# A change to a kernel

A Trainium2 kernel in raw Bass. Each change is traced through the code before it is run; then its result is given, and at the end why.

## The inputs

From the reference program:

~~~python
kernel_name = 'mk_decoder_postln_d1_seqx_r4_c6f8db'
~~~

The reference program's inputs, by name, type and shape:

~~~text
x: float32 [1, 2048, 256]
ctx_1024: float32 [1, 1601, 256]
L0_attn_Wq: float32 [256, 1024]
L0_attn_Wkv: float32 [256, 2048]
L0_attn_Wout: float32 [1024, 256]
L0_attn_b_out: float32 [256]
L0_attn_pos_emb: float32 [64, 64]
L0_xattn_Wq: float32 [256, 256]
L0_xattn_bq: float32 [256]
L0_xattn_Wk: float32 [256, 256]
L0_xattn_bk: float32 [256]
L0_xattn_Wv: float32 [256, 256]
L0_xattn_bv: float32 [256]
L0_xattn_Wo: float32 [256, 256]
L0_xattn_bo: float32 [256]
L0_ffn_U1: float32 [256, 64]
L0_ffn_V1: float32 [64, 1024]
L0_ffn_b1: float32 [1024]
L0_ffn_U2: float32 [1024, 64]
L0_ffn_V2: float32 [64, 256]
L0_ffn_b2: float32 [256]
~~~

## The kernel

This version passes the check below. Parts that the changes do not touch are left out, as marked.

~~~python
import concourse.bass as bass
from concourse import mybir
from contextlib import ExitStack
F32 = mybir.dt.float32
F32R = mybir.dt.float32r
I16 = mybir.dt.int16
I32 = mybir.dt.int32
ALU = mybir.AluOpType
ACT = mybir.ActivationFunctionType
AX = mybir.AxisListType
N, D = 2048, 256
H, C, T = 16, 64, 64
P = 128
NT = N // P
DC = D // P
BANK = 512
PAIRS = NT // 2
G = H * PAIRS
STEP = N // PAIRS
W = 176
# ... lines 21 to 31 stand in the diff
WINDOW0, WINDOW1 = 3, 6
FIRST = 4
LASTP = G - PAIRS
LASTV = G - NT
M = 1601
MT = (M + P - 1) // P
# ... lines 38 to 40 left out
def wait_apart(eng, sem, value, waited):
    eng.wait_ge(sem, value)
    eng.sem_inc(waited, 1)
def slots_before(g, late):
    if late:
        return SLOTS0 + SLOTS * LASTP + LATE_SLOTS * (g - LASTP)
    return SLOTS0 + SLOTS * g
class Slots:
    def __init__(self):
        self.last = [0, 1, 2, 3]
# ... lines 51 to 55 left out
def early_parts(A):
    flat = A["xT"][:, :, :].rearrange("p c n -> p (c n)")
# ... lines 58 to 62 left out
def load_early(eng, A, loaded):
    c, parts = A["ctx_1024"][0], early_parts(A)
    eng.dma_start(parts["cx"][:, 0:MT - 1, :],
                  c[0:(MT - 1) * P, :].rearrange("(t p) d -> p t d", p=P)).then_inc(loaded, 16)
    eng.dma_start(parts["cx"][0:MR, MT - 1, :], c[(MT - 1) * P:M, :]).then_inc(loaded, 16)
    eng.dma_start(parts["Wk2"], A["L0_xattn_Wk"].rearrange("(c p) n -> p c n", p=P)).then_inc(loaded, 16)
    for k in range(DC):
        eng.dma_start(parts["bk"][:, k:k + 1],
# ... lines 71 to 77 stand in the diff
        def pb(name, shape, dt=F32):
            return ctx.enter_context(nc.psum_tensor(name, shape, dt))
        def sem(name):
            return ctx.enter_context(nc.semaphore(name))
        xT = A["xT"]
        xv = sb("xv", [P, DC, P])
# ... lines 84 to 91 left out
        sums = sb("sums", [P, 2, 2])
        rowsum = sb("rowsum", [P, 2])
        q_far = sb("q_far", [P, P])
        k_near = sb("k_near", [C, 2, W + T])
        q_now = sb("q_now", [P, 2 * P])
        probs = sb("probs", [P, 2, N])
        probsT = sb("probsT", [P, 2, NT, P])
        table = sb("table", [P, T])
        tanh = sb("tanh", [P, 2, W])
        passed = sb("passed", [P, 2, W])
        near_table_in = sb("near_table_in", [P, 2, W])
        behind = sb("behind", [P, 2, W])
        cut = sb("cut", [P, 2, W])
        rnd = sb("rnd", [P, 2, W])
        frac = cut
        dist = sb("dist", [P, 2, W], I16)
        even = sb("even", [P, 2, W], I16)
        mask = sb("mask", [P, BITS, 2, W], I16)
        z = sb("z", [P, 2, 2, W])
# ... lines 111 to 117 stand in the diff
        mx = sb("mx", [P, 2, 4])
        nbias = sb("nbias", [P, 2])
        rsum = sb("rsum", [P, 2])
        Sc = pb("Sc", [P, 4 * BANK])
        rings = pb("rings", [P, 2, BANK])
# ... lines 123 to 126 left out
        near_win = rings[:, :, 0:W]
        near_E = rings[:, :, W:W + T]
        x_in = [sem(f"x_in{j}") for j in range(NT // 4)]
        pos_in = sem("pos_in")
        w_in = sem("w_in")
        xv_in = sem("xv_in")
        far_in = sem("far_in")
# ... lines 134 to 140 stand in the diff
        near_full = sem("near_full")
        near_out = sem("near_out")
        bank_full = sem("bank_full")
        exp_done = sem("exp_done")
        out_full = sem("out_full")
# ... lines 146 to 150 left out
        summed = sem("summed")
        dve_unit = sem("dve_unit")
        bias_ready = sem("bias_ready")
        rsum_done = sem("rsum_done")
        scanned = sem("scanned")
        shifted = sem("shifted")
        step_in = sem("step_in")
        rounded = sem("rounded")
        dist_in = sem("dist_in")
        z_in = sem("z_in")
        prod_done = sem("prod_done")
        corr_done = sem("corr_done")
        block = ctx.enter_context(nc.Block())
        UNIT = 3
        def queries(h, odd, block, unit=None):
            half = slice(0, C) if odd else slice(C, P)
            if unit is None:
                return qk[half, h % 2, int(odd), bass.ds(block // 2 * STEP, STEP)]
# ... lines 169 to 177 stand in the diff
            for j in range(NT // 4):
                sp.dma_start(xs[:, 4 * j:4 * j + 4, :],
                             x[0, 4 * j * P:4 * (j + 1) * P, :].rearrange("(t p) d -> p t d", p=P))\
                    .then_inc(x_in[j], 16)
            for half in range(2):
                sp.dma_start(cut[half * C:(half + 1) * C, 0, 0:T], pos[:, :]).then_inc(pos_in, 16)
            def load_far(g, odd):
                h, t = g // PAIRS, g % PAIRS
                for i in range(2):
                    rows = slice(0, C) if i else slice(C, P)
                    sp.dma_start(q_far[rows, :], queries(h, odd, t, i)).then_inc(far_in, 16)
            def load_near(h):
                sp.dma_start(k_near[:, h % 2, 0:W], qk[C:P, h % 2, 1, HALF - W:HALF]).then_inc(k_near_in, 16)
# ... lines 191 to 194 left out
            def weights(h, values=True):
                for part in range(2):
                    sp.dma_start(wqk[:, :, part * 2 * C:part * 2 * C + C],
                                 Wq[:, bass.ds(h * C, C)].rearrange("(c p) n -> p c n", p=P)).then_inc(w_in, 16)
                sp.dma_start(wqk[:, :, C:2 * C],
                             Wkv[:, bass.ds(h * C, C)].rearrange("(c p) n -> p c n", p=P)).then_inc(w_in, 16)
                if values:
                    sp.dma_start(wv[:, :, :],
                                 Wkv[:, bass.ds((h + 1) // 2 * 2 * C + H * C, 2 * C)]
                                 .rearrange("(c p) n -> p c n", p=P)).then_inc(w_in, 16)
            def load_tile(g):
                sp.dma_start(xv[:, :, :], xT[:, :, bass.ds((g % NT) * P, P)]).then_inc(xv_in, 16)
# ... lines 207 to 222 left out
            def body(g, odd, late=False, first=False, tile=True, far=True, head=False, near=False):
                base = slots_before(g, late)
                if far:
                    wait_apart(sp, near_full, g + 2, waited)
                    wait_apart(sp, slot_out, 8 + 2 * PAIRS if first else base - 4, waited)
# ... lines 228 to 234 left out
                wait_apart(sp, bank_full, g * 4 + 4, waited)
# ... lines 236 to 247 left out
            with sp.Fori(1, LASTV // PAIRS - 1) as h:
                body(h * PAIRS, False, head=True)
                body(h * PAIRS + 1, True, near=True)
                with sp.Fori(2, PAIRS, 2) as t:
# ... lines 252 to 256 left out
            with sp.Fori(LASTV - PAIRS + 2, LASTV, 2) as g:
# ... lines 258 to 262 left out
            with sp.Fori(LASTV + 2, LASTP, 2) as g:
                body(g, False, tile=False)
                body(g + 1, True, tile=False)
            sp.wait_ge(slot_full, slots_before(LASTP - 1, False) + Slots().values + 1)
            load_early(sp, A, A["ctx_in"])
            body(LASTP, False, late=True, tile=False, head=True)
            body(LASTP + 1, True, late=True, tile=False)
            with sp.Fori(LASTP + 2, G - 2, 2) as g:
                body(g, False, late=True, tile=False)
                body(g + 1, True, late=True, tile=False)
            body(G - 2, False, late=True, tile=False, far=False)
        @block.gpsimd
        def _(pool):
            nc.gpsimd.memset(fold[:, :], 0.0).then_inc(consts, 1)
            nc.gpsimd.memset(near_table_in[:, :, :], 0.0).then_inc(consts, 1)
            for half in range(2):
                pool.wait_ge(consts, 2 + half)
                nc.gpsimd.affine_select(out=fold[:, :], in_=fold[:, :], compare_op=ALU.not_equal, fill=1.0,
                                        base=-half * C, pattern=[[-1, C]], channel_multiplier=1).then_inc(consts, 1)
            pool.wait_ge(consts, 4)
            for odd in range(2):
                of_q, of_k = (slice(0, C), slice(C, P)) if odd else (slice(C, P), slice(0, C))
                nc.gpsimd.memset(qk_scale[of_q, odd:odd + 1], C ** -0.5).then_inc(consts, 1)
                nc.gpsimd.memset(qk_scale[of_k, odd:odd + 1], 1.0).then_inc(consts, 1)
            def start_table(c):
                pool.wait_ge(near_out, c * 2 + 2)
                if not (isinstance(c, int) and c == 0):
                    wait_apart(pool, corr_done, c, waited)
                nc.gpsimd.tensor_copy(z[:, 0, :, :], near_table_in[:, :, :]).then_inc(z_in, 1)
            def products(c):
# ... lines 293 to 304 stand in the diff
                act.wait_ge(slot_full, s + 1)
                nc.scalar.activation(xT[:, s % 2, s // 2 * BANK:(s // 2 + 1) * BANK], ring[s % 2][:, :],
                                     ACT.Copy).then_inc(slot_out, 1)
            act.wait_ge(consts, 8)
            act.wait_ge(dve_consts, 5)
            def project(s, odd, base, k, alone=False):
                h, b = s // PAIRS, (s + 7) % PAIRS
                act.wait_ge(slot_full, base + k + 1)
                nc.scalar.activation(qk[:, h % 2, int(odd), bass.ds(b // 2 * STEP, STEP)], ring[k % 2][:, 0:STEP],
                                     ACT.Copy, scale=qk_scale[:, int(odd):int(odd) + 1])\
                    .then_inc(slot_out, 2 if alone else 1)
            def first_values(s, base):
                act.wait_ge(slot_full, base + 2)
                nc.scalar.activation(V[:, 0:2, bass.ds(s * 2, 2), 0:C].rearrange("p e t c -> p t e c"),
                                     ring[1][:, 0:4 * C].rearrange("p (t e c) -> p t e c", c=C, e=2),
                                     ACT.Copy).then_inc(slot_out, 1)
            def values(g, base, k):
                act.wait_ge(slot_full, base + k + 1)
                nc.scalar.activation(V[:, bass.ds((g // NT + 1) % 2 * 2, 2), g % NT, 0:C],
                                     ring[k % 2][:, 0:2 * C].rearrange("p (e c) -> p e c", c=C),
                                     ACT.Copy).then_inc(slot_out, 1)
            def near_tanh(c):
                act.wait_ge(near_full, c + 1)
                nc.scalar.activation(tanh[:, :, :],
                                     near_win, ACT.Tanh, scale=-0.5).then_inc(near_out, 1)
# ... lines 330 to 336 stand in the diff
                                     bias=bias_rnd[:, :]).then_inc(rounded, 1)
            def distances(c):
                act.wait_ge(rounded, c + 1)
                nc.scalar.activation(dist[:, :, :], rnd[:, :, :], ACT.Identity, scale=2.0,
                                     bias=bias_dist[:, :]).then_inc(dist_in, 1)
            def near_table(c, first=False):
                if not first:
                    wait_apart(act, z_in, c, waited)
                nc.scalar.activation(near_table_in[:, :, W - T:W], near_E, ACT.Copy).then_inc(near_out, 1)
            for s in range(PAIRS):
                project(s, s % 2 == 0, 8 + s * 2, 0)
                first_values(s, 8 + s * 2)
                if s == WINDOW0:
                    near_tanh(0)
                    near_table(0, first=True)
# ... lines 352 to 365 left out
            def scale(g, u):
                h, t = g // PAIRS, g % PAIRS
                if u == 0:
                    act.wait_ge(rsum_done, g + 1)
                    wait_apart(act, turned, g + 1, waited)
                nc.scalar.activation(attn[:, t * 2 + u, bass.ds(h * C, C)], turns[:, u * C:(u + 1) * C], ACT.Copy,
                                     scale=rsum[:, u:u + 1]).then_inc(scaled, 1)
# ... lines 373 to 376 left out
            def exp_half(g, u, half):
                if half == 0:
                    act.wait_ge(bias_ready, g * 2 + u + 1)
                cols = slice(half * 2 * BANK, (half + 1) * 2 * BANK)
                nc.scalar.activation(probs[:, u, cols], Sc[:, cols], ACT.Exp, bias=nbias[:, u:u + 1],
                                     accum_out=sums[:, u, half:half + 1]).then_inc(exp_done, 1)
# ... lines 383 to 429 left out
        def _(pe):
# ... lines 431 to 461 left out
            def window(c, par):
                pe.wait_ge(far_in, c * 32 + 32)
                for i in range(2):
                    rows = slice(0, C) if i else slice(C, P)
                    keys = k_near[:, par, :] if i else qk[C:P, par, 1, HALF - W:QK]
                    last = nc.tensor.matmul(rings[:, i, 0:W + T], q_far[rows, :], keys,
                                            start=True, stop=True)
                last.then_inc(near_full, 1)
# ... lines 470 to 484 left out
            def logits(par, u, half):
                cols = slice(half * BANK, (half + 1) * BANK)
# ... lines 487 to 491 left out
                last.then_inc(bank_full, 1)
# ... lines 493 to 499 left out
            def outputs(g, base, slots, empty=True):
# ... lines 501 to 503 left out
                for t in range(NT):
                    if t % 4 == 0:
                        pe.wait_ge(slot_out, base + slots[t // 4] + 1)
                    half = t % 2 * C
# ... lines 508 to 518 left out
            def body(g, odd, par, late=False, first=False, proj=True, val=True, far=True, far_par=None,
# ... lines 520 to 525 left out
                if not first:
                    wait_apart(pe, exp_done, g * 4 - 1, waited)
                logits(par, 0, 0)
                if not first:
                    wait_apart(pe, exp_done, g * 4, waited)
# ... lines 531 to 537 left out
                if far:
                    wait_apart(pe, slot_out, base + at.now[0], waited)
                    window(g + 2, par if far_par is None else far_par)
                wait_apart(pe, exp_done, g * 4 + 1, waited)
                logits(par, 1, 0)
                wait_apart(pe, exp_done, g * 4 + 2, waited)
# ... lines 544 to 548 left out
                if not first:
# ... lines 550 to 555 left out
            def head(at, par, start=0, **kw):
# ... lines 557 to 559 left out
                with pe.Fori(2, PAIRS - 2, 2) as t:
                    body(at + t, False, par, **kw)
                    body(at + t + 1, True, par, **kw)
                if "late" in kw:
# ... lines 564 to 566 left out
            body(0, False, 0, first=True)
# ... lines 568 to 572 left out
            head(LASTP, 1, late=True, proj=False, val=False)
            body(G - 2, False, 1, late=True, proj=False, val=False, far=False)
            body(G - 1, True, 1, late=True, proj=False, val=False, far=False)
            base, at = slots_before(G, True), Slots()
            pe.wait_ge(exp_done, 4 * G)
            for n in range(4):
                transposes(1, base, at.last, n)
            outputs(G - 1, base, at.last)
            turns_of(G - 1)
# ... lines 582 to 588 stand in the diff
            dve.wait_ge(dve_consts, 5)
            dve.wait_ge(pos_in, 32)
            nc.vector.tensor_scalar(table[:, :], posx[:, ::-1], cut[:, 0, T - 1:T], float(C) ** 0.5,
                                    ALU.subtract, ALU.mult).then_inc(tabled, 1)
            dve.wait_ge(tabled, 1)
            for par in range(2):
# ... lines 595 to 630 stand in the diff
            def slopes(c):
                after(c, "shift 1")
                nc.vector.tensor_tensor(z[:, 1, :, 1:W], z[:, 0, :, 1:W], z[:, 0, :, 0:W - 1],
                                        ALU.subtract).then_inc(shifted, 1)
            def last_shift(c):
# ... lines 636 to 718 stand in the diff
                body(g)
            with dve.Fori(LASTP, G - 2) as g:
# ... lines 721 to 731 stand in the diff
        def pb(name, shape, dt=F32):
            return ctx.enter_context(nc.psum_tensor("all_" + name, shape, dt))
        def sem(name):
            return ctx.enter_context(nc.semaphore("all_" + name))
        satrow = sb("satrow", [P, 1])
        satone = sb("satone", [1, 1])
        flag = sb("flag", [1, 1], I32)
        xT = sb("xT", [P, DC, N])
# ... lines 740 to 743 left out
        qT = sb("qT", [C, N])
        kT = sb("kT", [C, N])
        V = sb("V", [P, NT, VW])
        q_now = sb("q_now", [C, P])
        posx = sb("posx", [C, T])
        table = sb("table", [C, T])
        etab = sb("etab", [P, T])
        slope = sb("slope", [P, T])
        probs = sb("probs", [P, N])
        rem = sb("rem", [P, N])
        piece = sb("piece", [P, N])
        enc = sb("enc", [P, N])
        ones = sb("ones", [P, N])
        probsT = sb("probsT", [P, NT, P])
        nbias = sb("nbias", [P, 1])
        rsum = sb("rsum", [P, 1])
        Sc = pb("Sc", [P, 4 * BANK])
# ... lines 761 to 764 left out
        sat_done = sem("sat_done")
        sat_turned = sem("sat_turned")
        flag_ready = sem("flag_ready")
# ... lines 768 to 782 left out
        exp_done = sem("exp_done")
        out_full = sem("out_full")
        rsum_done = sem("rsum_done")
# ... lines 786 to 792 left out
        def needed(eng):
            eng.wait_ge(flag_ready, 1)
            return eng.value_load(flag[0:1, 0:1], min_val=0, max_val=1)
        @block.sync
        def _(sp):
            with sp.If(needed(sp) > 0):
# ... lines 799 to 806 left out
                with sp.Fori(0, H) as h:
# ... lines 808 to 811 left out
                    for s in range(PAIRS):
                        wait_apart(sp, slot_full, h * HEAD + (X_SLOTS + 2 * (N // BANK) + s), waited)
                        sp.dma_start(xv[:, :, :], xT[:, :, s * 2 * P:(s + 1) * 2 * P]).then_inc(xv_in, 16)
        @block.scalar
        def _(act):
            with act.If(needed(act) > 0):
# ... lines 818 to 821 left out
                for s in range(X_SLOTS):
                    half, c = s // 4, s % 4 // 2
                    at = half * N // 2 + s % 2 * BANK
                    empty(s, s % 2, xT[:, c, at:at + BANK], ring[s % 2][:, :])
                with act.Fori(0, H) as h:
                    base = h * HEAD + X_SLOTS
                    for b in range(N // BANK):
                        empty(base + b, b % 2, qT[:, b * BANK:(b + 1) * BANK], ring[b % 2][0:C, :],
                              scale=C ** -0.5)
# ... lines 831 to 835 left out
                    with act.Fori(0, NT) as t:
                        u = h * NT + t
                        act.wait_ge(slot_out, h * HEAD + t * 4 + (X_SLOTS + PROJ))
                        nc.scalar.activation(q_now[:, :], qT[:, bass.ds(t * P, P)], ACT.Copy).then_inc(q_ready, 1)
                        act.wait_ge(logits_full, u + 1)
                        nc.scalar.activation(probs[:, :], Sc[:, :], ACT.Tanh, scale=0.5).then_inc(tanh_done, 1)
                        nc.scalar.activation(etab[:, :], tab[:, 0:T], ACT.Copy).then_inc(etab_done, 1)
                        act.wait_ge(bias_ready, u + 1)
                        nc.scalar.activation(probs[:, :], enc[:, :], ACT.Exp, bias=nbias[:, 0:1])\
                            .then_inc(exp_done, 1)
# ... lines 846 to 849 left out
        def _(pe):
            pe.wait_ge(sat_done, 1)
            nc.tensor.transpose(out[0:1, 0:P], satrow[:, 0:1], ident[:, :]).then_inc(sat_turned, 1)
            with pe.If(needed(pe) > 0):
                for s in range(X_SLOTS):
                    half, c = s // 4, s % 4 // 2
                    pe.wait_ge(x_in, 16 * half + 16)
# ... lines 857 to 864 left out
                with pe.Fori(0, H) as h:
                    base = h * HEAD + X_SLOTS
                    wait_apart(pe, w_in, h * 48 + 48, waited)
                    for n in range(2 * (N // BANK)):
# ... lines 869 to 884 left out
                    with pe.Fori(0, NT) as t:
                        u = h * NT + t
                        wait_apart(pe, q_ready, u + 1, waited)
                        for b in range(4):
                            nc.tensor.matmul(Sc[:, b * BANK:(b + 1) * BANK], q_now[:, :],
                                             kT[:, b * BANK:(b + 1) * BANK], start=True, stop=True)
                        nc.tensor.matmul(tab[:, 0:T], q_now[:, :], table[:, :], start=True, stop=True)\
                            .then_inc(logits_full, 1)
                        wait_apart(pe, exp_done, u + 1, waited)
                        for s in range(4):
                            wait_apart(pe, slot_out, h * HEAD + t * 4 + (X_SLOTS + PROJ + s - 1), waited)
                            for j in range(4):
                                lo = (4 * s + j) * P
                                last = nc.tensor.transpose(ring[s % 2][:, j * P:(j + 1) * P], probs[:, lo:lo + P],
                                                           ident[:, :])
# ... lines 900 to 903 left out
                                                    start=k == 0, stop=k == NT - 1)
                        last.then_inc(out_full, 1)
        @block.gpsimd
        def _(pool):
            with pool.If(needed(pool) > 0):
# ... lines 909 to 919 stand in the diff
                nc.vector.tensor_scalar(table[:, :], posx[:, :][:, ::-1], posx[:, T - 1:T], float(C) ** 0.5,
                                        ALU.subtract, ALU.mult).then_inc(consts, 1)
                nc.vector.memset(slope[:, :], 0.0).then_inc(consts, 1)
                dve.wait_ge(consts, 4)
                def after(u, n):
                    wait_apart(dve, stepped, u * STEPS + n, waited)
                with dve.Fori(0, H) as h:
                    with dve.Fori(0, NT) as t:
                        u = h * NT + t
                        wait_apart(dve, tanh_done, u + 1, waited)
                        nc.vector.tensor_tensor_scan(rem[:, ::-1], probs[:, ::-1], ones[:, :], 0.0,
                                                     ALU.add, ALU.add).then_inc(stepped, 1)
                        after(u, 1)
                        nc.vector.tensor_scalar(rem[:, :], rem[:, :], 2.0 * (T - 1), None,
                                                ALU.min).then_inc(stepped, 1)
                        wait_apart(dve, etab_done, u + 1, waited)
                        nc.vector.tensor_tensor(slope[:, 1:T], etab[:, 0:T - 1], etab[:, 1:T],
                                                ALU.subtract).then_inc(stepped, 1)
                        after(u, 3)
                        nc.vector.tensor_scalar(slope[:, 1:T], slope[:, 1:T], 0.5, None, ALU.mult)\
                            .then_inc(stepped, 1)
                        nc.vector.tensor_scalar(enc[:, :], rem[:, :], 0.0, etab[:, T - 1:T],
                                                ALU.mult, ALU.add).then_inc(stepped, 1)
                        after(u, 5)
                        with dve.Fori(0, T - 1) as p:
# ... lines 945 to 948 left out
                            nc.vector.scalar_tensor_tensor(enc[:, :], piece[:, :], slope[:, bass.ds(T - 1 - p, 1)],
                                                           enc[:, :], ALU.mult, ALU.add)
                            nc.vector.tensor_scalar(rem[:, :], rem[:, :], -2.0, None, ALU.add).then_inc(pieced, 1)
                            wait_apart(dve, pieced, at + 2, piece_waited)
                        nc.vector.tensor_tensor(enc[:, :], Sc[:, :], enc[:, :], ALU.add).then_inc(stepped, 1)
                        after(u, 6)
                        nc.vector.tensor_reduce(nbias[:, :], enc[:, :], AX.X, ALU.max, negate=True)\
                            .then_inc(bias_ready, 1)
                        wait_apart(dve, out_full, u + 1, waited)
                        nc.vector.reciprocal(rsum[:, :], out[:, C:VW]).then_inc(rsum_done, 1)
                        wait_apart(dve, rsum_done, u + 1, waited)
                        nc.vector.tensor_scalar(attn[:, t, bass.ds(h * C, C)], out[:, 0:C], rsum[:, 0:1],
                                                None, ALU.mult).then_inc(out_read, 1)
def cross_and_ffn(nc, A, out):
    with ExitStack() as ctx:
        def sb(name, shape, dt=F32):
            return ctx.enter_context(nc.sbuf_tensor(name, shape, dt))
        def pb(name, shape, dt=F32):
            return ctx.enter_context(nc.psum_tensor(name, shape, dt))
        def sem(name):
            return ctx.enter_context(nc.semaphore(name))
        ident, attn, started, waited = A["ident"], A["attn"], A["ident_ready"], A["waited"]
# ... lines 971 to 1018 left out
        half = sb("half", [P, 1])
        mx = sb("mx2", [P, 4])
        nbias = sb("nbias2", [P, 1])
        rs = sb("rs2", [P, 1])
        Sc = pb("Sc2", [P, 4 * BANK])
# ... lines 1024 to 1039 left out
        exp_done = sem("exp_done2")
# ... lines 1041 to 1077 left out
        def _(sp):
            for dst, name in ((Wv2, "L0_xattn_Wv"), (Wout, "L0_attn_Wout"),
                              (Wq2, "L0_xattn_Wq"), (Wo2, "L0_xattn_Wo"), (U1, "L0_ffn_U1"), (U2, "L0_ffn_U2")):
                sp.dma_start(dst[:, :, :], A[name].rearrange("(c p) n -> p c n", p=P)).then_inc(loaded, 16)
            sp.dma_start(V1[0:R, :], A["L0_ffn_V1"]).then_inc(loaded, 16)
            sp.dma_start(V1[R:R + 1, :], A["L0_ffn_b1"].rearrange("(a n) -> a n", a=1)).then_inc(loaded, 16)
            sp.dma_start(V2[:, :], A["L0_ffn_V2"]).then_inc(loaded, 16)
            for k in range(DC):
                sp.dma_start(bq[:, k:k + 1],
                             A["L0_xattn_bq"][k * P:(k + 1) * P].rearrange("(p a) -> p a", a=1)).then_inc(loaded, 16)
# ... lines 1088 to 1091 left out
            def load(t):
                sp.dma_start(at[:, :], attn[:, t, :]).then_inc(at_in, 16)
                sp.dma_start(xin[:, :], A["x"][0, bass.ds(t * P, P), :]).then_inc(xin_in, 16)
            def store(t):
                wait_apart(sp, res_done, t + 1, waited)
                sp.dma_start(out[0, bass.ds(t * P, P), :], res[:, :]).then_inc(stored, 16)
# ... lines 1098 to 1113 left out
        def _(pool):
            nc.gpsimd.memset(half[:, :], -0.5).then_inc(const2, 1)
# ... lines 1116 to 1121 left out
            def inverse_deviation(k, norm):
                wait_apart(pool, var_done, k + 1, waited)
                nc.gpsimd.tensor_scalar(ve[:, norm:norm + 1], mv[:, norm, 1:2], EPS, 1.0,
                                        ALU.add, ALU.mult).then_inc(eps_done, 1)
# ... lines 1126 to 1128 left out
            def input_residual(t):
# ... lines 1130 to 1133 left out
                nc.gpsimd.tensor_tensor(xb[:, :], xin[:, :], b_out[:, :], ALU.add).then_inc(xb_done, 1)
            def body(t, X=True, Z=True):
                s = numbered(NORM, ("X" if X else "") + ("Z" if Z else ""))
                base = at_iteration(NORM, t, 0)
                if Z:
                    inverse_deviation(base + s["x2"], 1)
                    pool.wait_ge(x2_done, t)
                    nc.gpsimd.tensor_tensor(x2b[:, :], x2[:, :], b2[:, :], ALU.add).then_inc(x2b_done, 1)
# ... lines 1142 to 1157 left out
            nc.gpsimd.tensor_tensor(x2b[:, :], x2[:, :], b2[:, :], ALU.add).then_inc(x2b_done, 1)
            inverse_deviation(base + 1, 2)
        @block.scalar
        def _(act):
# ... lines 1162 to 1180 left out
            def body(t, stages):
# ... lines 1182 to 1194 left out
                if "Y" in stages:
                    act.wait_ge(bias_ready, t + 1)
                    nc.scalar.activation(pr[:, :], Sc[:, 0:M], ACT.Exp, bias=nbias[:, 0:1]).then_inc(exp_done, 1)
# ... lines 1198 to 1228 left out
        def _(pe):
# ... lines 1230 to 1264 left out
            def body(t, stages):
# ... lines 1266 to 1296 left out
                X, Y, Z = (q in stages for q in "XYZ")
# ... lines 1298 to 1300 left out
                if Y:
                    if not (isinstance(t, int) and t == 0):
                        pe.wait_ge(exp_done, t)
# ... lines 1304 to 1331 left out
                if Y:
                    pe.wait_ge(exp_done, t + 1)
# ... lines 1334 to 1398 left out
        def _(dve):
            def norm(k, mk, which, y, residual, dst, signal):
                dve.wait_ge(misc_full, mk + 1)
                nc.vector.tensor_tensor(y[:, :], misc[:, 0:D], residual, ALU.add).then_inc(misc_read, 1)
# ... lines 1403 to 1406 left out
            def scaled(k, which, y, dst, signal):
                dve.wait_ge(rstd_done, k + 1)
                nc.vector.tensor_scalar(dst[:, :], y[:, :], mv[:, which, 0:1], rstd[:, which:which + 1],
                                        ALU.subtract, ALU.mult).then_inc(signal, 1)
            def body(t, stages):
                X, Y, Z = (q in stages for q in "XYZ")
# ... lines 1413 to 1423 left out
                if Y:
# ... lines 1425 to 1428 left out
                    nc.vector.tensor_reduce(nbias[:, 0:1], mx[:, :], AX.X, ALU.max, negate=True)\
                        .then_inc(bias_ready, 1)
                if X:
                    dve.wait_ge(xb_done, t + 2)
                    norm(base + s["x1"], base + s["x1"], 0, y1, xb[:, :], x1, x1_done)
                    if not (isinstance(t, int) and t < 0):
                        dve.wait_ge(x1b_done, t + 1)
                    scaled(base + s["x1"], 0, y1, x1, x1_done)
                if Y:
# ... lines 1438 to 1440 left out
                    nc.vector.scalar_tensor_tensor(cn[:, :], acc[:, 0:D], rs[:, 0:1], bv[:, :],
                                                   ALU.mult, ALU.add).then_inc(cn_done, 1)
                if Z:
                    dve.wait_ge(x2b_done, t)
                    norm(base + s["x3"], base + s["x3"], 2, y3, x2b[:, :], res, res_done)
                    if not (isinstance(t, int) and t == 1):
                        dve.wait_ge(stored, (t - 1) * 16)
                    scaled(base + s["x3"], 2, y3, res, res_done)
            def bank_max(b):
                lo, w = MB[b]
                nc.vector.tensor_reduce(mx[:, b:b + 1], Sc[:, lo:lo + w], AX.X, ALU.max).then_inc(maxed, 1)
            dve.wait_ge(loaded, LOADS * 16)
            body(-1, "X")
            body(0, "XY")
            body(1, "XYZ")
            with dve.Fori(2, NT - 1) as t:
# ... lines 1457 to 1459 left out
def layer(nc, A, out):
    ctx = ExitStack()
    with ctx:
        def sb(name, shape, dt=F32):
            return ctx.enter_context(nc.sbuf_tensor(name, shape, dt))
        A["attn"] = sb("attn", [P, NT, H * C])
# ... lines 1466 to 1472 stand in the diff
            @block.gpsimd
            def _(pool):
                nc.gpsimd.memset(ident[:, :], 0.0).then_inc(ident_ready, 1)
                pool.wait_ge(ident_ready, 1)
                nc.gpsimd.affine_select(out=ident[:, :], in_=ident[:, :], compare_op=ALU.not_equal, fill=1.0,
                                        base=0, pattern=[[-1, P]], channel_multiplier=1).then_inc(ident_ready, 1)
        attention(nc, A)
        general_attention(nc, A)
        cross_and_ffn(nc, A, out)
# ... lines 1482 to 1484 left out
def kernel(**inputs):
# ... lines 1486 to 1495 left out
    out = nc.dram_tensor("out_0_dram", (1, N, D), _mybir.dt.float32, kind="ExternalOutput").ap()
# ... lines 1497 to 1499 left out
~~~

## The check

Each version is built for the chip and then run in the instruction-level simulator with its race detector on. The run must end, and the outputs must be finite and agree with the reference within bounds. A version can fail by a data race, a semaphore race, a deadlock, NaN or inf, wrong values, a read of memory that it has not written, or a refusal by the build. The simulator fills memory that was never written with NaN and refuses most reads of bytes that still belong to an earlier tile.

## Change 1, to the kernel above

~~~diff
--- before.py
+++ after.py
@@ -21,11 +21,11 @@
 BITS = 7
 VW = C + 1
 RND = 1.5 * 2.0 ** 23
-TO_STEPS = 0.5 - 2.0 ** -23
+TO_STEPS = 1.0 - 2.0 ** -22
 TAIL = N - W
 HALF = N // 2
 QK = HALF + T
-SATURATED = -(2.0 * (W - T + 1) - 1.0)
+SATURATED = (W - T + 1) - 0.5
 SLOTS0 = 8 + 2 * PAIRS - 4
 SLOTS = 10
 LATE_SLOTS = 8
@@ -71,7 +71,7 @@
                       A["L0_xattn_bk"][k * P:(k + 1) * P].rearrange("(p a) -> p a", a=1)).then_inc(loaded, 16)
 def attention(nc, A):
     x, Wq, Wkv, pos = A["x"], A["L0_attn_Wq"], A["L0_attn_Wkv"], A["L0_attn_pos_emb"]
-    ident, attn, satmin, started, waited = A["ident"], A["attn"], A["satmin"], A["ident_ready"], A["waited"]
+    ident, attn, furthest_all, started, waited = A["ident"], A["attn"], A["furthest_all"], A["ident_ready"], A["waited"]
     with ExitStack() as ctx:
         def sb(name, shape, dt=F32):
             return ctx.enter_context(nc.sbuf_tensor(name, shape, dt))
@@ -111,7 +111,7 @@
         prod = sb("prod", [P, 2, W])
         corr = prod
         zeros = sb("zeros", [P, W])
-        bias_one = sb("bias_one", [P, 1])
+        bias_half = sb("bias_half", [P, 1])
         bias_rnd = sb("bias_rnd", [P, 1])
         bias_dist = sb("bias_dist", [P, 1])
         posx = cut[:, 0, 0:T]
@@ -134,7 +134,7 @@
         now_in = sem("now_in")
         consts = sem("consts")
         dve_consts = sem("dve_consts")
-        ramped = sem("ramped")
+        compared = sem("compared")
         tabled = sem("tabled")
         slot_full = sem("slot_full")
         slot_out = sem("slot_out")
@@ -169,9 +169,8 @@
             return qk[half, h % 2, int(odd), bass.ds(block // 2 * STEP + unit * P, P)]
         SCANS = ["scan 0", "scan 1"]
         SC = len(SCANS)
-        CHAIN = (["even"] + [f"mask {b}" for b in reversed(range(BITS))] + ["fractions"]
-                 + [f"shift {b}" for b in reversed(range(1, BITS))]
-                 + ["slopes", "last shift"])
+        CHAIN = ["mask 6", "even", "mask 5", "shift 6", "mask 4", "shift 5", "mask 3", "shift 4", "mask 2",
+                 "shift 3", "fractions", "shift 2", "mask 1", "mask 0", "shift 1", "slopes", "last shift"]
         CH = len(CHAIN)
         @block.sync
         def _(sp):
@@ -293,12 +292,27 @@
                 pool.wait_ge(shifted, c * CH + CH)
                 nc.gpsimd.tensor_tensor(prod[:, :, 1:W], frac[:, :, 1:W], z[:, 1, :, 1:W],
                                         ALU.mult).then_inc(prod_done, 1)
+            def corrections(c):
+                wait_apart(pool, prod_done, c + 1, waited)
+                nc.gpsimd.tensor_tensor(corr[:, :, 1:W], prod[:, :, 1:W], z[:, 0, :, 1:W],
+                                        ALU.add).then_inc(corr_done, 1)
+            def furthest(c):
+                wait_apart(pool, scanned, c * SC + SC, waited)
+                nc.gpsimd.tensor_copy(furthest_all[:, bass.ds(c * 2, 2)], behind[:, :, 0]).then_inc(compared, 1)
             pool.wait_ge(dve_consts, 5)
+            furthest(0)
             start_table(0)
             products(0)
-            with pool.Fori(1, G) as c:
+            corrections(0)
+            furthest(1)
+            with pool.Fori(1, G - 1) as c:
                 start_table(c)
                 products(c)
+                corrections(c)
+                furthest(c + 1)
+            start_table(G - 1)
+            products(G - 1)
+            corrections(G - 1)
         @block.scalar
         def _(act):
             for s in range(8):
@@ -330,7 +344,7 @@
             def steps(c):
                 act.wait_ge(near_out, c * 2 + 1)
                 nc.scalar.activation(passed[:, :, :], tanh[:, :, :], ACT.Identity,
-                                     bias=bias_one[:, :]).then_inc(step_in, 1)
+                                     scale=0.5, bias=bias_half[:, :]).then_inc(step_in, 1)
             def positions(c):
                 act.wait_ge(scanned, c * SC + SC)
                 nc.scalar.activation(rnd[:, :, :], behind[:, :, :], ACT.Identity, scale=TO_STEPS,
@@ -582,7 +596,7 @@
         @block.vector
         def _(dve):
             nc.vector.memset(zeros[:, :], 0.0).then_inc(dve_consts, 1)
-            nc.vector.memset(bias_one[:, :], 1.0).then_inc(dve_consts, 1)
+            nc.vector.memset(bias_half[:, :], 0.5).then_inc(dve_consts, 1)
             nc.vector.memset(bias_rnd[:, :], RND).then_inc(dve_consts, 1)
             nc.vector.memset(bias_dist[:, :], -2.0 * RND).then_inc(dve_consts, 1)
             nc.vector.memset(z[:, :, :, :], 0.0).then_inc(dve_consts, 1)
@@ -595,36 +609,33 @@
                 nc.vector.tensor_copy(k_near[:, par, W:W + T], table[0:C, :])
                 last = nc.vector.tensor_copy(qk[C:P, par, 1, HALF:QK], table[C:P, :])
             last.then_inc(tabled, 1)
-            nc.vector.memset(satmin[:, :], 1e30).then_inc(ramped, 1)
             def after_scan(c, step):
                 wait_apart(dve, scanned, c * SC + (SCANS.index(step) + 1), waited)
             def after(c, step):
                 wait_apart(dve, shifted, c * CH + (CHAIN.index(step) + 1), waited)
             def scan_positions(c):
                 dve.wait_ge(step_in, c + 1)
+                if not (isinstance(c, int) and c == 0):
+                    wait_apart(dve, compared, c, waited)
                 for i in range(2):
-                    nc.vector.tensor_tensor_scan(behind[:, i, ::-1], passed[:, i, ::-1], zeros[:, :], -1.0,
+                    nc.vector.tensor_tensor_scan(behind[:, i, ::-1], passed[:, i, ::-1], zeros[:, :], -0.5,
                                                  ALU.add, ALU.add).then_inc(scanned, 1)
-            def saturation(c):
-                after_scan(c, "scan 1")
-                nc.vector.scalar_tensor_tensor(satmin[:, :], behind[:, :, 0], -1.0, satmin[:, :],
-                                               ALU.mult, ALU.min).then_inc(ramped, 1)
-            def masks(c):
-                dve.wait_ge(dist_in, c + 1)
+            def mask_of(c, b):
+                nc.vector.tensor_scalar(mask[:, b, :, :], dist[:, :, :], 2 << b, None,
+                                        ALU.bitwise_and).then_inc(shifted, 1)
+            def evens(c):
                 nc.vector.tensor_scalar(even[:, :, :], dist[:, :, :], (4 << BITS) - 4, 1,
                                         ALU.bitwise_and, ALU.bitwise_or).then_inc(shifted, 1)
-                for b in reversed(range(BITS)):
-                    nc.vector.tensor_scalar(mask[:, b, :, :], dist[:, :, :], 2 << b, None,
-                                            ALU.bitwise_and).then_inc(shifted, 1)
             def fractions(c):
                 after(c, "even")
-                nc.vector.tensor_tensor(frac[:, :, :], behind[:, :, :], even[:, :, :],
-                                        ALU.subtract).then_inc(shifted, 1)
+                nc.vector.scalar_tensor_tensor(frac[:, :, :], even[:, :, :], -0.5, behind[:, :, :],
+                                               ALU.mult, ALU.add).then_inc(shifted, 1)
             def shift(c, b):
-                top = b == BITS - 1
-                after(c, "fractions" if top else f"shift {b + 1}")
-                if top:
+                if b == BITS - 1:
+                    after(c, f"mask {b}")
                     wait_apart(dve, z_in, c + 1, waited)
+                else:
+                    after(c, f"shift {b + 1}")
                 k = W - (1 << b)
                 nc.vector.copy_predicated(z[:, 0, :, 0:k], mask[:, b, :, 0:k],
                                           z[:, 0, :, 1 << b:W]).then_inc(shifted, 1)
@@ -636,83 +647,71 @@
                 after(c, "slopes")
                 nc.vector.copy_predicated(z[:, 1, :, 1:W - 1], mask[:, 0, :, 1:W - 1],
                                           z[:, 1, :, 2:W]).then_inc(shifted, 1)
-            def corrections(c):
-                dve.wait_ge(prod_done, c + 1)
-                nc.vector.scalar_tensor_tensor(corr[:, :, 1:W], prod[:, :, 1:W], 0.5, z[:, 0, :, 1:W],
-                                               ALU.mult, ALU.add).then_inc(corr_done, 1)
+            def first_shifts(c):
+                dve.wait_ge(dist_in, c + 1)
+                mask_of(c, 6)
+                evens(c)
+                mask_of(c, 5)
+                shift(c, 6)
+                mask_of(c, 4)
+                shift(c, 5)
+                mask_of(c, 3)
+                shift(c, 4)
+                mask_of(c, 2)
+                shift(c, 3)
+                fractions(c)
+                shift(c, 2)
+                mask_of(c, 1)
+                mask_of(c, 0)
             def half_max(g, u, half):
                 dve.wait_ge(bank_full, g * 4 + (u * 2 + half + 1))
-                nc.vector.tensor_reduce(mx[:, u, half:half + 1], Sc[:, half * HALF:(half + 1) * HALF], AX.X,
-                                        ALU.max).then_inc(dve_unit, 1)
-            def add_window(g, u):
-                dve.wait_ge(bank_full, g * 4 + (u * 2 + 2))
+                cols = slice(HALF, TAIL + 1) if half else slice(0, HALF)
+                nc.vector.tensor_reduce(mx[:, u, half:half + 1], Sc[:, cols], AX.X, ALU.max).then_inc(dve_unit, 1)
+            def window(g, u):
                 dve.wait_ge(corr_done, g + 1)
-                nc.vector.tensor_tensor(Sc[:, TAIL + 1:N], Sc[:, TAIL + 1:N], corr[:, u, 1:W],
-                                        ALU.add).then_inc(dve_unit, 1)
-            def window_max(g, u):
-                dve.wait_ge(dve_unit, g * 2 * UNIT + (u * UNIT + 2))
-                half_max(g, u, 1)
+                nc.vector.tensor_tensor_reduce(Sc[:, TAIL + 1:N], Sc[:, TAIL + 1:N], corr[:, u, 1:W], 1.0, -3.0e38,
+                                               ALU.add, ALU.max, mx[:, u, 2:3]).then_inc(dve_unit, 1)
             def bias(g, u):
                 dve.wait_ge(dve_unit, g * 2 * UNIT + (u * UNIT + UNIT))
-                nc.vector.tensor_reduce(nbias[:, u:u + 1], mx[:, u, 0:2], AX.X, ALU.max,
+                nc.vector.tensor_reduce(nbias[:, u:u + 1], mx[:, u, 0:3], AX.X, ALU.max,
                                         negate=True).then_inc(bias_ready, 1)
+            def add_halves(g):
+                dve.wait_ge(exp_done, g * 4 + 4)
+                nc.vector.tensor_reduce(rowsum[:, :], sums[:, :, :], AX.X, ALU.add).then_inc(summed, 1)
             def invert(g, used=True):
-                wait_apart(dve, summed, g * 2 + 2, waited)
+                wait_apart(dve, summed, g + 1, waited)
                 if used:
                     wait_apart(dve, scaled, g * 2, waited)
                 nc.vector.reciprocal(rsum[:, :], rowsum[:, :]).then_inc(rsum_done, 1)
-            def add_halves(g, u):
-                dve.wait_ge(exp_done, g * 4 + u * 2 + 2)
-                nc.vector.tensor_tensor(rowsum[:, u:u + 1], sums[:, u, 0:1], sums[:, u, 1:2],
-                                        ALU.add).then_inc(summed, 1)
             def body(g, late=False, first=False, second=False, chain=True, scan=True):
                 c = g + 1
-                base = slots_before(g, late)
                 half_max(g, 0, 0)
                 if not first:
-                    corrections(g)
-                add_window(g, 0)
-                window_max(g, 0)
-                bias(g, 0)
-                if not first:
-                    add_halves(g - 1, 1)
-                if chain:
-                    masks(c)
-                if chain:
-                    fractions(c)
-                    for b in reversed(range(2, BITS)):
-                        shift(c, b)
-                half_max(g, 1, 0)
-                add_window(g, 1)
-                window_max(g, 1)
-                bias(g, 1)
+                    add_halves(g - 1)
+                half_max(g, 0, 1)
+                window(g, 0)
                 if not first:
                     invert(g - 1, used=not second)
+                bias(g, 0)
+                if chain:
+                    first_shifts(c)
+                half_max(g, 1, 0)
+                half_max(g, 1, 1)
+                window(g, 1)
+                bias(g, 1)
+                if chain:
+                    shift(c, 1)
                 if scan:
                     scan_positions(c + 1)
                 if chain:
-                    shift(c, 1)
-                if scan:
-                    saturation(c + 1)
-                if chain:
                     slopes(c)
-                if not scan:
-                    dve.wait_ge(rsum_done, g)
-                add_halves(g, 0)
-                if chain:
                     last_shift(c)
-            dve.wait_ge(ramped, 1)
             scan_positions(0)
-            saturation(0)
-            masks(0)
-            fractions(0)
-            for b in reversed(range(1, BITS)):
-                shift(0, b)
+            first_shifts(0)
+            shift(0, 1)
             slopes(0)
             last_shift(0)
-            corrections(0)
             scan_positions(1)
-            saturation(1)
             body(0, first=True)
             body(1, second=True)
             with dve.Fori(2, LASTP) as g:
@@ -721,11 +720,11 @@
                 body(g, late=True)
             body(G - 2, late=True, scan=False)
             body(G - 1, late=True, chain=False, scan=False)
-            add_halves(G - 1, 1)
+            add_halves(G - 1)
             invert(G - 1)
 def general_attention(nc, A):
     x, Wq, Wkv, pos = A["x"], A["L0_attn_Wq"], A["L0_attn_Wkv"], A["L0_attn_pos_emb"]
-    ident, attn, satmin, waited = A["ident"], A["attn"], A["satmin"], A["waited"]
+    ident, attn, furthest_all, waited = A["ident"], A["attn"], A["furthest_all"], A["waited"]
     with ExitStack() as ctx:
         def sb(name, shape, dt=F32):
             return ctx.enter_context(nc.sbuf_tensor("all_" + name, shape, dt))
@@ -909,11 +908,11 @@
                 nc.gpsimd.memset(V[:, :, C:VW], 1.0).then_inc(consts, 1)
         @block.vector
         def _(dve):
-            nc.vector.tensor_reduce(satrow[:, :], satmin[:, :], AX.X, ALU.min).then_inc(sat_done, 1)
+            nc.vector.tensor_reduce(satrow[:, :], furthest_all[:, :], AX.X, ALU.max).then_inc(sat_done, 1)
             dve.wait_ge(sat_turned, 1)
-            nc.vector.tensor_reduce(satone[:, :], out[0:1, 0:P], AX.X, ALU.min).then_inc(sat_done, 1)
+            nc.vector.tensor_reduce(satone[:, :], out[0:1, 0:P], AX.X, ALU.max).then_inc(sat_done, 1)
             dve.wait_ge(sat_done, 2)
-            nc.vector.tensor_scalar(flag[:, :], satone[:, :], SATURATED, None, ALU.is_lt).then_inc(flag_ready, 1)
+            nc.vector.tensor_scalar(flag[:, :], satone[:, :], SATURATED, None, ALU.is_gt).then_inc(flag_ready, 1)
             with dve.If(needed(dve) > 0):
                 nc.vector.memset(ones[:, :], 1.0).then_inc(consts, 1)
                 dve.wait_ge(pos_in, 16)
@@ -1466,7 +1465,7 @@
         A["xT"] = sb("xT", [P, DC, N])
         A["ctx_in"] = ctx.enter_context(nc.semaphore("ctx_in"))
         A["ident"] = ident = sb("ident", [P, P])
-        A["satmin"] = sb("satmin", [P, 2])
+        A["furthest_all"] = sb("furthest_all", [P, 2 * G])
         A["waited"] = ctx.enter_context(nc.semaphore("waited"))
         A["ident_ready"] = ident_ready = ctx.enter_context(nc.semaphore("ident_ready"))
         with nc.Block() as block:
~~~

### Trace

1. The hunks in order.
   - Constants: TO_STEPS and SATURATED rescaled.
   - `satmin` becomes `furthest_all` ([P, 2*G]).
   - `bias_one` becomes `bias_half`; semaphore `ramped` becomes `compared`.
   - CHAIN: reordered list of `shifted` steps.
   - Pool: gains `corrections` (`corr_done`) and `furthest` (`compared`).
   - ACT `steps`: scale 0.5, bias 0.5.
   - DVE setup: memset of `bias_half`; the `satmin` memset goes.
   - DVE chain: `scan_positions`, `mask_of`, `evens`, `fractions`, `shift`, `first_shifts`.
   - DVE softmax: `half_max`, `window`, `bias`, `add_halves`, `invert`, body order, prologue and tail.
   - general_attention: the flag by max and `is_gt`.
   - layer: `furthest_all` allocated.

2. Arithmetic. Let S be the sum of sigmoids. Before, `passed` is tanh+1 and `behind` = 2S-1. Now `passed` is 0.5·tanh+0.5 and `behind` = S-0.5, exactly half. TO_STEPS doubles, so `rnd` and `dist` keep their values. `frac` was 2S-1-even; now `even * -0.5 + behind` is half of that. The old correction multiplied `prod` by 0.5; Pool now adds `prod` unscaled. These agree. The old flag was -behind < -(2·113-1), so behind > 225; the new one is behind > 112.5, again half. Values agree.

3. `furthest_all`: G = 16·8 = 128, so 256 floats, 1024 bytes per partition against 8 before; growth is small. Are all columns written? `furthest(0)`, `furthest(1)`, then c+1 = 2..127 from `Fori(1, G - 1)`: columns 0..255. The cross-engine read comes after DVE met `corr_done` = 128 in `window(G-1, ·)`; `corrections(127)` follows `furthest(127)` on Pool and depends on later DVE work, and the blocks lie between. No hole is printed there.

4. `behind` overwritten while Pool reads it? `scan_positions(c)` waits `compared` ≥ c, and `furthest(c-1)` makes that count. For c=1: 1, from `furthest(0)`, which needs `scanned` ≥ 2. Middle, g=50, c=51: `scan_positions(52)` wants `compared` 52, from `furthest(51)`, issued after `corrections(50)`, which needs only `last_shift(50)`. Last scan, c=127, wants 127. No cycle between Pool and DVE.

5. `frac`, `z`, `prod`. `fractions(g+1)` follows `window(g, 0)`, which waits `corr_done` g+1, so `products(g)` has read `frac` and `z`. `products(g+1)` overwrites `prod`/`corr` after `shifted` reaches `last_shift(g+1)`, issued after `bias(g, 1)`, whose `dve_unit` wait covers `window(g, 1)`. `start_table(c)` waits `corr_done` c, so `z[:, 0]` has been read. Ordered.

6. `window`: `tensor_tensor_reduce` has one PSUM tensor input, one SBUF input, an fp32 PSUM output and an SBUF accumulator, which VectorE may use. The second half covers 1024..1872 and the window 1873..2047, so all 2048 columns enter the max. The removed `bank_full` wait is met by the preceding `half_max(g, u, 1)`. `dve_unit` still gains 3 per unit: `bias(0,0)` waits 3, `bias(0,1)` 6, `bias(127,1)` 768. Columns 0..2 of `mx` are all written.

7. Sums. `add_halves(g-1)` waits `exp_done` 4g, one `summed` per g; `invert(g-1)` waits `summed` ≥ g. Could ACT overwrite `sums` early? `exp_half(g, 0, 0)` needs `bias_ready` 2g+1, and `bias(g, 0)` follows `invert`'s wait. Closed. `rowsum` at the tail: `invert(G-2)` is followed by `bias(G-1, 1)`, waiting for `window(G-1,1)`, issued after the `invert`; closed.

8. `invert(g-1)` now precedes `bias(g, 0)` and waits `scaled` 2(g-1), which `scale(g-2, ·)` gives. Does ACT issue `scale(g-2)` ahead of `exp_half(g, 0, 0)`? The ACT body is in left-out lines, so this stays open and is not counted.

9. The CHAIN counts. The list numbers are mask 6=1, even=2, mask 5=3, shift 6=4, mask 4=5, shift 5=6, mask 3=7, shift 4=8, mask 2=9, shift 3=10, fractions=11, shift 2=12, mask 1=13, mask 0=14, shift 1=15, slopes=16, last shift=17. `first_shifts`, then `shift(c, 1)`, `slopes`, `last_shift`, issue in that order. So indices match.

10. Does each predicated copy wait for its mask? shift 6 waits 1, its own mask. shift 5 waits 4, covering mask 5 at 3. shift 4 waits 6, covering mask 4 at 5. shift 3 waits 8, covering 7. shift 2 waits 10, covering 9. `fractions` waits 2, covering even. `slopes` waits 15 and `last_shift` 16, covering mask 0 at 14. But shift 1 executes `after(c, f"shift {b + 1}")`, that is shift 2 = 12, while mask 1 is 13. Its wait does not reach the mask it reads.

11. Does something else close it? In `body`, between `first_shifts(c)` and `shift(c, 1)` stand two `half_max`, `window(g, 1)` and `bias(g, 1)`, the last waiting `dve_unit` = 6g+6. That increment comes from instructions issued after mask 1 on the strict FIFO of VectorE, so mask 1 is done. All body trips close.

12. The prologue: `first_shifts(0)` ends `mask_of(c, 1)`, `mask_of(c, 0)`, and `shift(0, 1)` follows directly. The only wait is `shifted` ≥ 12, met by shift 2, before mask 1's increment. `copy_predicated(z[:, 0, :, 0:k], mask[:, 1, ...])` then reads bytes that `mask_of(0, 1)` writes with no semaphore between. The Trainium skill (VectorE page) says the DRAIN does not make a same-engine read-after-write safe and that the compiler wants a semaphore. It also measures that one intervening DVE op removes the stale read, and `mask_of(0, 0)` is such an op; so values may come out right, but order is still not established by any wait. Before, `shift(0, 1)` stood behind `fractions`, issued after all masks, so every mask was waited for.

13. Weighing. The unwaited read of `mask[:, 1]` in the prologue is there on every schedule and comes early, at the first chain. A detector that orders accesses by semaphores should report it as a data race. The remaining doubts are whether an intervening op satisfies it, and the unseen ACT order of step 8, a possible hang. Forecast: a data race on `mask` between `mask_of(0, 1)` and `shift(0, 1)`.

Verdict before the run: it fails with a data race (chance of passing: 27 in 100).

### Result

The version failed with a data race.

~~~text
RaceCondition: Single-core race (core 0)
READ(mask) without proper synchronization with prior op WRITE(mask) which is DVE instruction #25, but this READ is only synchronized with DVE instructions through #24.
Prior Instruction I-14141 : DVE TensorScalarPtr out=[dt.int16@mask_set+352:[[2464, 128], [1, 352]]] in=[dt.int16@dist_set:[[352, 128], [1, 352]], 4] op0=AluOpType.bitwise_and reverse0=False op1=AluOpType.bypass reverse1=False apply_transpose=False is_tensor_scalar_addr=False is_scalar_tensor_tensor=False is_tensor_tensor_scan=False negate_second_output=False  update:S[shifted]++1
Current Instruction I-14145 : DVE CopyPredicated out=[dt.float32@z_set:[[704, 128], [176, 2], [1, 174]]] in=[dt.int16@mask_set+352:[[2464, 128], [176, 2], [1, 174]], dt.float32@z_set+2:[[704, 128], [176, 2], [1, 174]]]  update:S[shifted]++1
~~~

## Trying a fix

Step 12 found this fault. The WRITE at `mask_set+352`, DVE instruction #25, is `mask_of(0, 1)`, count 13; the READ, I-14145, is `shift(0, 1)`. Its wait for "shift 2", count 12, reaches #24. It must wait for the later of both producers; every other shift already does.

~~~diff
--- before.py
+++ after.py
@@ -636,5 +636,5 @@
                     wait_apart(dve, z_in, c + 1, waited)
                 else:
-                    after(c, f"shift {b + 1}")
+                    after(c, max(f"mask {b}", f"shift {b + 1}", key=CHAIN.index))
                 k = W - (1 << b)
                 nc.vector.copy_predicated(z[:, 0, :, 0:k], mask[:, b, :, 0:k],
~~~

For shift 1 the wait becomes 13, covering both mask 1 and shift 2; shifts 5 to 2 keep waits 4, 6, 8 and 10. Mask 1 is issued before the wait, so no cycle arises, and CHAIN and its 17 increments stay. The main risk is a later fault hidden by the early stop: the earlier `invert` against the unseen ACT order, or another unseen count. The printed orders otherwise agree, so passing is likely. Chance of passing: 84 in 100.

The patched version deadlocked.

~~~text
DeadlockException: Deadlock detected!
simulate(): machine quiescent with 10 timeline(s) still parked — deadlock:
  Core 0: DVE waits for ACT, ACT waits for DVE.
  The program has branches, so an instruction said to be still to come may never run.
  Core 0: DVE is stuck at I-14312 (EventSemaphore, just before kernel.py:685): scaled (Sem127) is 0 and must be >= 2. ACT I-1400 (Activation, kernel.py:385) would add 1, but comes 6 instructions after I-1375, where ACT is stuck; 19 more instructions would add to it.
  Core 0: ACT is stuck at I-1375 (Activation, kernel.py:395): bias_ready (Sem130) is 4 and must be >= 5. DVE I-14321 (TensorReduce, kernel.py:676) would add 1, but comes 3 instructions after I-14312, where DVE is stuck; 7 more instructions would add to it.
[cut]
~~~

### A second try, on top of the first

The first fault is gone; one it hid now shows, the open point of step 8. DVE, at I-14312 in `invert(1)` of `body(2)`, needs `scaled` 2, but it is 0. ACT waits in `exp_half(2, 0, 0)` for `bias_ready` 5, and the `scaled` increment named stands 6 instructions later. The fifth increment is `bias(2, 0)`, behind `invert(1)`. The change's move of `invert(g - 1)` ahead of `bias(g, 0)` closed this cycle. A repair can release the exponentials first. After `bias(g, 1)` is where the passing version inverted; a place between the biases rests on ACT lines left out. There `body(G - 1)` leaves `invert(G - 2)` reading `rowsum` with no DVE wait that covers it before `add_halves(G - 1)` writes, so the tail needs a covering wait or an explicit drain: here `rsum_done` G - 1, as the removed `rsum_done` wait supplied.

~~~diff
--- before.py
+++ after.py
@@ -691,6 +691,4 @@
                 half_max(g, 0, 1)
                 window(g, 0)
-                if not first:
-                    invert(g - 1, used=not second)
                 bias(g, 0)
                 if chain:
@@ -700,4 +698,6 @@
                 window(g, 1)
                 bias(g, 1)
+                if not first:
+                    invert(g - 1, used=not second)
                 if chain:
                     shift(c, 1)
@@ -721,4 +721,5 @@
             body(G - 2, late=True, scan=False)
             body(G - 1, late=True, chain=False, scan=False)
+            dve.wait_ge(rsum_done, G - 1)
             add_halves(G - 1)
             invert(G - 1)
~~~

`bias_ready` 2g+1 and 2g+2 no longer depend on `scaled`, as in the passing version, so ACT can reach its scaling. `summed` still counts g before `invert(g - 1)`, and `bias(g, 0)` waits for `window(g, 0)`, issued after `add_halves(g - 1)`, so `sums` stays protected. Chained bodies order `rowsum` through the wait in `slopes`; the tail has its own. A later hidden fault remains possible, but the printed counts agree, so passing is likely. Chance of passing: 87 in 100.

The patched version passed the check.

The run confirms both patches together; the patched version was not run on a chip. They cure both faults but give up the early `invert(g - 1)`. The tail wait was not tested alone, so its need is not proven. "no longer depend on `scaled`" is too wide: in the middle bodies `invert(g - 2)` of `body(g - 1)` still waits for 2(g - 2). Issuing and listing mask 1 ahead of shift 2 would also mend the race.

## Why change 1 failed

The race is decided by the checker's rule, shown in its message: program order on one engine does not order a read after a write. In the starting kernel all masks preceded `fractions`, for which shift 6 waited. The VectorE page asks for a semaphore too, yet measured that one intervening DVE op removes the stale read. `mask_of(0, 0)` intervenes, so by that measurement a chip would likely read correctly; not run.

The second fault follows another rule: an engine must not wait for work that its partner issues only after a signal still to come from that engine. The starting kernel put `bias(g, 0)` and `bias(g, 1)` ahead of `invert(g - 1)`, so ACT could pass its exponentials and reach the scaling before DVE depended on it.

The trace in hindsight. Steps 10 to 12 decided the race: the mask's count, what closes the body trips, and the prologue that lacks it. The first run settles the doubt in step 13 whether an intervening op satisfies the checker: it does not. Step 8 asked the right question about `scaled` and rightly left it open; the run of the first try answered it at g = 2: ACT issues the `scaled` increments that DVE needs only after `exp_half(2, 0, 0)`, and with `invert(g - 1)` ahead of `bias(g, 0)` that order is a deadlock. The patched version has `invert(g - 1)` after `bias(g, 1)`.

To carry over. When a chain of steps counted on one semaphore is reordered, recompute for every read the index of its producer against the count waited for, and do it separately for the prologue, where the waits between body steps are missing. When a wait moves ahead of a signal, check that the engine that must meet the wait does not need that signal first.
